# A change to a kernel

A Trainium2 kernel in Tile for eight cores. Each change is traced through the code before it is run; then its result is given, and at the end why.

## The kernel

This version passes the check below. Lines that stand in the diff are not repeated here, as marked.

~~~python
import ml_dtypes
import numpy as np
import concourse.tile as tile
from concourse import mybir
F32 = mybir.dt.float32
BF16 = mybir.dt.bfloat16
I32 = mybir.dt.int32
AF = mybir.ActivationFunctionType
ALU = mybir.AluOpType
AX = mybir.AxisListType
P = 128
T = 4
H = 16
NE = 8
FT = 4
SCALE = 8.0 ** -0.5
LN_EPS = 1e-5
# ... lines 18 to 23 stand in the diff
    ident = np.eye(P, dtype=np.float32)
    p = np.arange(P)
    mask = np.zeros((P, 4, P), np.float32)
    for j in range(4):
        mask[(p // 8) % 4 == j, j, :] = 1.0
    return np.concatenate([ident, mask.reshape(P, 4 * P)], axis=1).astype(ml_dtypes.bfloat16)
def kernel(tc, ins, outs):
    nc = tc.nc
    out = outs[0]
    x_in = ins["L0_attn_encodings"]
    cst_d = nc.inline_tensor(_consts(), name="kconsts")
# ... lines 35 to 71 stand in the diff
        nc.sync.dma_start(out=w1[:, 3, :], in_=ins["L1_attn_Wo"][:, :])
# ... lines 73 to 290 stand in the diff
~~~

## The check

Each version is built for the chip and then run in the instruction-level simulator with its race detector on. The run must end, and the outputs must be finite and agree with the reference within bounds. A version can fail by a data race, a semaphore race, a deadlock, NaN or inf, wrong values, a read of memory that it has not written, or a refusal by the build. The simulator fills memory that was never written with NaN and refuses most reads of bytes that still belong to an earlier tile. Tile gives a tile its slot at its first write; tiles of one tag take their slots in the order in which the code first writes them, while other ready work may be reordered; a deadlock over slots is found when the kernel is built.

## Change 1, to the kernel above

~~~diff
--- before.py
+++ after.py
@@ -18,6 +18,7 @@
 DEN_EPS = 1e-8
 EXP_SET = "natural_log_exp_and_others"
 GROUP = [list(range(8))]
+MB = 3
 def input_shard_spec():
     return {"L0_attn_encodings": (("core_a", "core_b", "hbm"), None, None)}
 def _consts():
@@ -35,37 +36,34 @@
     import contextlib
     with contextlib.ExitStack() as ctx:
         cp = ctx.enter_context(tc.sbuf_pool(name="cp", bufs=1))
-        wk = ctx.enter_context(tc.sbuf_pool(name="wk", bufs=2))
-        pp = ctx.enter_context(tc.sbuf_pool(name="pp", bufs=6))
+        wk = ctx.enter_context(tc.sbuf_pool(name="wk", bufs=4))
+        pp = ctx.enter_context(tc.sbuf_pool(name="pp", bufs=7))
         ps_s = ctx.enter_context(tc.psum_pool(name="ps_s", bufs=2))
         ps_v = ctx.enter_context(tc.psum_pool(name="ps_v", bufs=1))
-        ps_a = ctx.enter_context(tc.psum_pool(name="ps_a", bufs=1))
-        ps_m = ctx.enter_context(tc.psum_pool(name="ps_m", bufs=2))
+        ps_m = ctx.enter_context(tc.psum_pool(name="ps_m", bufs=MB))
+        ctx.enter_context(tc.manual_schedule())
         def ct(name, shape, dt=BF16):
             return cp.tile(shape, dt, name=name)
         xb = ct("xb", [P, T, P])
         nc.sync.dma_start(out=xb[:], in_=x_in[0].rearrange("(t p) d -> p t d", p=P))
+        w0 = ct("w0", [P, 4, P])
+        nc.sync.dma_start(out=w0[:, 0:3, :], in_=ins["L0_attn_attn_w"].rearrange("(c p) i -> p c i", p=P))
         cst = ct("cst", [P, 5 * P])
         nc.sync.dma_start(out=cst[:], in_=cst_d[:, :])
         ident = cst[:, 0:P]
-        maskrep = cst[:, P:]
-        w0 = ct("w0", [P, 4, P])
-        aw = ins["L0_attn_attn_w"].rearrange("(h c d) i -> c h d i", h=H, c=3)
-        for c in range(3):
-            nc.sync.dma_start(out=w0[:, c, :], in_=aw[c])
-        nc.sync.dma_start(out=w0[:, 3, :], in_=ins["L0_attn_out_w"][:, :])
-        ab = ct("ab", [P, 3])
-        abv = ins["L0_attn_attn_b"].rearrange("(h c d) -> c h d", h=H, c=3)
-        for c in range(3):
-            nc.sync.dma_start(out=ab[:, c : c + 1], in_=abv[c])
+        mask3 = cst[:, P:].rearrange("p (j q) -> p j q", j=4)
+        brow = ct("brow", [1, 9 * P])
+        def row(name):
+            return ins[name].rearrange("(o n) -> o n", o=1)
+        nc.sync.dma_start(out=brow[:, 0 : 3 * P], in_=row("L0_attn_attn_b"))
         wfc = ct("wfc", [P, T, P])
         nc.sync.dma_start(out=wfc[:], in_=ins["L0_ffn_w_fc"].rearrange("(t p) d -> p t d", p=P))
+        nc.sync.dma_start(out=brow[:, 3 * P : 7 * P], in_=row("L0_ffn_b_fc"))
         wpj = ct("wpj", [P, 4 * P])
         nc.sync.dma_start(out=wpj[:], in_=ins["L0_ffn_w_proj"][:, :])
-        brow = ct("brow", [1, 6 * P])
-        nc.sync.dma_start(out=brow[:, 0 : 4 * P], in_=ins["L0_ffn_b_fc"].rearrange("(o n) -> o n", o=1))
-        nc.sync.dma_start(out=brow[:, 4 * P : 5 * P], in_=ins["L0_ffn_b_proj"].rearrange("(o n) -> o n", o=1))
-        nc.sync.dma_start(out=brow[:, 5 * P :], in_=ins["L0_attn_out_b"].rearrange("(o n) -> o n", o=1))
+        nc.sync.dma_start(out=w0[:, 3, :], in_=ins["L0_attn_out_w"][:, :])
+        nc.sync.dma_start(out=brow[:, 7 * P : 8 * P], in_=row("L0_ffn_b_proj"))
+        nc.sync.dma_start(out=brow[:, 8 * P :], in_=row("L0_attn_out_b"))
         w1 = ct("w1", [P, 4, P])
         nc.sync.dma_start(out=w1[:, 0, :], in_=ins["L1_attn_Wq"][:, :])
         nc.sync.dma_start(out=w1[:, 1:3, :], in_=ins["L1_attn_Wkv"].rearrange("(c p) d -> p c d", p=P))
@@ -73,218 +71,485 @@
         wg = ct("wg", [P, NE, FT * P])
         wu = ct("wu", [P, NE, FT * P])
         wd = ct("wd", [P, NE, FT, P])
-        nc.gpsimd.dma_start(out=wg[:], in_=ins["L1_ffn_Wg"].rearrange("e d f -> d e f"))
-        nc.gpsimd.dma_start(out=wu[:], in_=ins["L1_ffn_Wu"].rearrange("e d f -> d e f"))
-        nc.gpsimd.dma_start(out=wd[:], in_=ins["L1_ffn_Wd"].rearrange("e (p c) d -> p e c d", c=FT))
+        nc.sync.dma_start(out=wu[:], in_=ins["L1_ffn_Wu"].rearrange("e d f -> d e f"))
+        nc.sync.dma_start(out=wg[:], in_=ins["L1_ffn_Wg"].rearrange("e d f -> d e f"))
+        nc.sync.dma_start(out=wd[:], in_=ins["L1_ffn_Wd"].rearrange("e (p c) d -> p e c d", c=FT))
         nc.scalar.preload_act_table_set(EXP_SET)
         epst = ct("epst", [P, 1], F32)
         nc.vector.memset(epst[:], LN_EPS)
-        ones = ct("ones", [P, P])
+        ones = ct("ones", [P, 4 * P])
         nc.vector.memset(ones[:], 1.0)
-        def transpose4(dst, srcs, eng):
-            n = len(srcs)
-            pt = ps_m.tile([P, 2 * 512], BF16, name="pt", tag="m")
+        one1 = ones[0:1, 0:P]
+        held = [0]
+        def mtile(name, dt=F32):
+            held[0] += 1
+            assert held[0] <= MB, name
+            return ps_m.tile([P, 512 if dt == F32 else 1024], dt, name=name, tag="m")
+        def mfree():
+            held[0] -= 1
+        def room(k=1):
+            return held[0] + k <= MB
+        bg = []
+        def add(prio, gen):
+            bg.append([prio, len(bg), gen])
+            bg.sort(key=lambda g: (g[0], g[1]))
+        def slot(width=3):
+            for g in list(bg[:width]):
+                try:
+                    next(g[2])
+                except StopIteration:
+                    bg.remove(g)
+        def drain(pred):
+            n = 0
+            while not pred():
+                slot(4)
+                n += 1
+                assert n < 2000
+        done = set()
+        def transposes(pt, srcs):
             for i, s in enumerate(srcs):
                 nc.tensor.transpose(pt[:, i * P : (i + 1) * P], s, ident)
-            if eng == "act":
-                nc.scalar.copy(dst, pt[:, 0 : n * P])
-            else:
-                nc.vector.tensor_copy(dst, pt[:, 0 : n * P])
         def quant_scale(src3, nb, nm):
-            am = wk.tile([P, nb], F32, name=f"am_{nm}", tag="am")
+            am = wk.tile([P, nb], F32, name=f"am_{nm}", tag="am", bufs=4)
             nc.vector.tensor_reduce(am[:], src3, axis=AX.X, op=ALU.max, apply_absolute_value=True)
+            yield
             nc.vector.tensor_scalar(am[:], am[:], 2.0**-126, None, op0=ALU.max)
             ai = am[:].bitcast(I32)
+            yield
             nc.vector.tensor_scalar(ai, ai, 0x7F800000, None, op0=ALU.bitwise_and)
-            mg = wk.tile([P, nb], F32, name=f"mg_{nm}", tag="mg")
+            yield
+            mg = wk.tile([P, nb], F32, name=f"mg_{nm}", tag="mg", bufs=4)
             nc.vector.tensor_scalar(mg[:], am[:], 1.5 * 2.0**20, None, op0=ALU.mult)
+            yield
             return mg
-        def quant(dst3, src3, nb, nm, eng):
-            mg = quant_scale(src3, nb, nm)
+        def quant(dst3, src3, nb, nm, e1, e2):
+            mg = yield from quant_scale(src3, nb, nm)
             mb = mg[:].unsqueeze(2).broadcast_to([P, nb, 32])
-            tmp = wk.tile([P, nb, 32], F32, name=f"qt_{nm}", tag="qt")
-            eng.tensor_tensor(tmp[:], src3, mb, op=ALU.add)
-            eng.tensor_tensor(dst3, tmp[:], mb, op=ALU.subtract)
+            tmp = wk.tile([P, nb, 32], F32, name=f"qt_{nm}", tag="qt", bufs=4)
+            e1.tensor_tensor(tmp[:], src3, mb, op=ALU.add)
+            yield
+            e2.tensor_tensor(dst3, tmp[:], mb, op=ALU.subtract)
+            yield
         def b32(ap):
             return ap.rearrange("p (b k) -> p b k", k=32)
-        def ln_stats(srcs, nm):
-            n = len(srcs)
-            mv = wk.tile([P, n, 2], F32, name=f"mv_{nm}", tag="mv")
-            for i, s in enumerate(srcs):
-                st = wk.tile([P, 6], F32, name=f"st_{nm}{i}", tag="st")
-                nc.vector.bn_stats(st[:], s)
-                nc.vector.bn_aggr(mv[:, i, :], st[:])
-            rs = wk.tile([P, n], F32, name=f"rs_{nm}", tag="rs")
-            nc.scalar.activation(rs[:], mv[:, :, 1], AF.Ln, bias=epst[:])
-            nc.scalar.activation(rs[:], rs[:], AF.Exp, scale=-0.5)
-            return mv, rs
-        mv0, rs0 = ln_stats([xb[:, t, :] for t in range(T)], "l0")
-        xn = ct("xn", [P, T, P], F32)
-        xnb = ct("xnb", [P, T, P])
-        for t in range(T):
-            nc.vector.tensor_scalar(xn[:, t, :], xb[:, t, :], mv0[:, t, 0:1], rs0[:, t : t + 1], op0=ALU.subtract, op1=ALU.mult)
-        nc.vector.tensor_copy(xnb[:], xn[:])
+        def flat(t3):
+            return t3[:].rearrange("p c d -> p (c d)")
+        def bn(src, mv, nm):
+            st = wk.tile([P, 6], F32, name=f"st_{nm}", tag="st", bufs=4)
+            nc.vector.bn_stats(st[:], src)
+            nc.vector.bn_aggr(mv, st[:])
         w0T = ct("w0T", [P, 4, P])
-        transpose4(w0T[:].rearrange("p c d -> p (c d)"), [w0[:, c, :] for c in range(4)], "act")
-        wfq = ct("wfq", [P, T, P])
-        quant(b32(wfq[:].rearrange("p t d -> p (t d)")), b32(wfc[:].rearrange("p t d -> p (t d)")), 16, "wf", nc.gpsimd)
-        wpq = ct("wpq", [P, 4 * P])
-        quant(b32(wpq[:]), b32(wpj[:]), 16, "wp", nc.gpsimd)
-        wfT = ct("wfT", [P, T * P])
-        transpose4(wfT[:], [wfq[:, c, :] for c in range(4)], "act")
-        wpT = ct("wpT", [P, 4, P])
-        transpose4(wpT[:].rearrange("p c d -> p (c d)"), [wpq[:, c * P : (c + 1) * P] for c in range(4)], "act")
         w1T = ct("w1T", [P, 4, P])
-        transpose4(w1T[:].rearrange("p c d -> p (c d)"), [w1[:, c, :] for c in range(4)], "act")
+        wTs = [w0T, w1T]
         xnT = [ct(f"xnT{l}", [P, T * P]) for l in range(2)]
-        transpose4(xnT[0][:], [xnb[:, t, :] for t in range(T)], "dve")
         kT = [ct(f"kT{l}", [P, T * P]) for l in range(2)]
         qm = [ct(f"qm{l}", [P, T, 4 * P]) for l in range(2)]
         va = [ct(f"va{l}", [P, T, H * 9]) for l in range(2)]
         for l in range(2):
             nc.gpsimd.memset(va[l][:], 1.0)
-        def qkv(l, t0, nt, wT):
-            n = nt * P
-            sl = slice(t0 * P, t0 * P + n)
-            pk = ps_m.tile([P, 512], F32, name=f"pk{l}_{t0}", tag="m")
-            nc.tensor.matmul(pk[:, 0:n], wT[:, 1, :], xnT[l][:, sl], start=True, stop=True)
+        xn = ct("xn", [P, T, P], F32)
+        xnb = ct("xnb", [P, T, P])
+        xq = ct("xq", [P, T * P])
+        xqT = ct("xqT", [P, T * P])
+        wfq = ct("wfq", [P, T, P])
+        wfT = ct("wfT", [P, T * P])
+        wpq = ct("wpq", [P, 4 * P])
+        wpT = ct("wpT", [P, 4, P])
+        hg = ct("hg", [P, T, 512], F32)
+        xres = ct("xres", [P, T, P], F32)
+        x1 = ct("x1", [P, T, P], F32)
+        y1 = ct("y1", [P, T, P], F32)
+        rec = ct("rec", [P, 2, T, H], F32)
+        qb = brow[0:1, 0 : 3 * P].rearrange("o (h c d) -> o c h d", h=H, c=3)
+        def mm_k(l, t, n):
+            pk = mtile(f"pk{l}_{t}")
+            sl = slice(t * P, (t + n) * P)
             if l == 0:
-                nc.vector.tensor_scalar(kT[l][:, sl], pk[:, 0:n], ab[:, 1:2], None, op0=ALU.add)
-            else:
-                nc.vector.tensor_copy(kT[l][:, sl], pk[:, 0:n])
-            pq = ps_m.tile([P, 512], F32, name=f"pq{l}_{t0}", tag="m")
-            nc.tensor.matmul(pq[:, 0:n], wT[:, 0, :], xnT[l][:, sl], start=True, stop=True)
-            for t in range(nt):
-                pqb = pq[:, t * P : (t + 1) * P].unsqueeze(1).broadcast_to([P, 4, P])
-                mk = maskrep.rearrange("p (j q) -> p j q", j=4)
-                o = qm[l][:, t0 + t, :].rearrange("p (j q) -> p j q", j=4)
+                nc.tensor.matmul(pk[:, 0 : n * P], bq2[0:1, P : 2 * P], ones[0:1, 0 : n * P], start=True, stop=False)
+            nc.tensor.matmul(pk[:, 0 : n * P], wTs[l][:, 1, :], xnT[l][:, sl], start=l == 1, stop=True)
+            return pk
+        def mm_q(l, t, n):
+            pq = mtile(f"pq{l}_{t}")
+            sl = slice(t * P, (t + n) * P)
+            if l == 0:
+                nc.tensor.matmul(pq[:, 0 : n * P], bq2[0:1, 0:P], ones[0:1, 0 : n * P], start=True, stop=False)
+            nc.tensor.matmul(pq[:, 0 : n * P], wTs[l][:, 0, :], xnT[l][:, sl], start=l == 1, stop=True)
+            return pq
+        def mm_v(l, t, n):
+            pv = mtile(f"pvv{l}_{t}")
+            for i in range(n):
+                o = pv[:, i * P : (i + 1) * P]
                 if l == 0:
-                    nc.vector.scalar_tensor_tensor(o, pqb, ab[:, 0:1], mk, op0=ALU.add, op1=ALU.mult)
-                else:
-                    nc.vector.tensor_tensor(o, pqb, mk, op=ALU.mult)
-            pv = ps_m.tile([P, 512], F32, name=f"pvv{l}_{t0}", tag="m")
-            for t in range(nt):
-                nc.tensor.matmul(pv[:, t * P : (t + 1) * P], xnT[l][:, (t0 + t) * P : (t0 + t + 1) * P], wT[:, 2, :], start=True, stop=True)
-            o = va[l][:, t0 : t0 + nt, :].rearrange("p t (h e) -> p (t h) e", e=9)[:, :, 0:8]
-            nc.vector.tensor_copy(o, pv[:, 0:n].rearrange("p (th e) -> p th e", e=8))
-        qkv(0, 0, T, w0T)
-        xq = ct("xq", [P, T * P])
-        quant(b32(xq[:]), b32(xn[:].rearrange("p t d -> p (t d)")), 16, "xq", nc.vector)
-        xqT = ct("xqT", [P, T * P])
-        transpose4(xqT[:], [xq[:, t * P : (t + 1) * P] for t in range(T)], "dve")
-        hg = ct("hg", [P, T, 512], F32)
-        for t in range(T):
-            pf = ps_m.tile([P, 512], F32, name=f"pf{t}", tag="m")
-            nc.tensor.matmul(pf[:], xqT[:, t * P : (t + 1) * P], wfT[:], start=True, stop=False)
-            nc.tensor.matmul(pf[:], ones[0:1, :], brow[0:1, 0 : 4 * P], start=False, stop=True)
-            nc.scalar.activation(hg[:, t, :], pf[:], AF.Gelu)
-        bvr = ct("bvr", [P, P])
-        nc.vector.tensor_scalar(bvr[:], ones[:], ab[:, 2:3], None, op0=ALU.mult)
-        pb = ps_m.tile([P, 512], F32, name="pb", tag="m")
-        nc.tensor.matmul(pb[:, 0:P], bvr[:], w0T[:, 3, :], start=True, stop=False)
-        nc.tensor.matmul(pb[:, 0:P], ones[0:1, :], brow[0:1, 4 * P : 5 * P], start=False, stop=False)
-        nc.tensor.matmul(pb[:, 0:P], ones[0:1, :], brow[0:1, 5 * P :], start=False, stop=True)
-        bbc = ct("bbc", [P, P], F32)
-        nc.vector.tensor_copy(bbc[:], pb[:, 0:P])
-        xres = ct("xres", [P, T, P], F32)
-        for t in range(T):
-            nc.gpsimd.tensor_tensor(xres[:, t, :], xb[:, t, :], bbc[:], op=ALU.add)
-        def ffn_back(t):
+                    nc.tensor.matmul(o, one1, bq2[0:1, 2 * P :], start=True, stop=False)
+                nc.tensor.matmul(o, xnT[l][:, (t + i) * P : (t + i + 1) * P], wTs[l][:, 2, :], start=l == 1, stop=True)
+            return pv
+        def ev_k(l, t, n, pk, eng):
+            dst = kT[l][:, t * P : (t + n) * P]
+            eng(dst, pk[:, 0 : n * P])
+            mfree()
+        def ev_q(l, t, pq, i):
+            pqb = pq[:, i * P : (i + 1) * P].unsqueeze(1).broadcast_to([P, 4, P])
+            nc.vector.tensor_tensor(qm[l][:, t + i, :].rearrange("p (j q) -> p j q", j=4), pqb, mask3, op=ALU.mult)
+        def ev_v(l, t, n, pv, eng):
+            o = va[l][:, t : t + n, :].rearrange("p t (h e) -> p (t h) e", e=9)[:, :, 0:8]
+            eng(o, pv[:, 0 : n * P].rearrange("p (th e) -> p th e", e=8))
+            mfree()
+        dve_copy = nc.vector.tensor_copy
+        act_copy = nc.scalar.copy
+        bq2 = ct("bq2", [1, 3 * P])
+        mv0 = ct("mv0", [P, T, 2], F32)
+        rs0 = ct("rs0", [P, T], F32)
+        nc.gpsimd.tensor_copy(bq2[:].rearrange("o (c h d) -> o c h d", c=3, h=H), qb)
+        pw = mtile("pw0", BF16)
+        transposes(pw, [w0[:, c, :] for c in range(3)])
+        bn(xb[:, 0, :], mv0[:, 0, :], "x0")
+        nc.scalar.activation(rs0[:, 0:1], mv0[:, 0:1, 1], AF.Ln, bias=epst[:])
+        nc.scalar.activation(rs0[:, 0:1], rs0[:, 0:1], AF.Exp, scale=-0.5)
+        for t in range(1, T):
+            bn(xb[:, t, :], mv0[:, t, :], f"x{t}")
+        nc.scalar.activation(rs0[:, 1:], mv0[:, 1:, 1], AF.Ln, bias=epst[:])
+        nc.scalar.activation(rs0[:, 1:], rs0[:, 1:], AF.Exp, scale=-0.5)
+        nc.scalar.copy(w0T[:, 0:3, :].rearrange("p c (h d) -> p c h d", h=H), pw[:, 0 : 3 * P].rearrange("p (h c d) -> p c h d", h=H, c=3))
+        mfree()
+        def ln0(dst, t):
+            nc.vector.tensor_scalar(dst[:, t, :], xb[:, t, :], mv0[:, t, 0:1], rs0[:, t : t + 1], op0=ALU.subtract, op1=ALU.mult)
+        ln0(xnb, 0)
+        px = mtile("px0", BF16)
+        transposes(px, [xnb[:, 0, :]])
+        act_copy(xnT[0][:, 0:P], px[:, 0:P])
+        mfree()
+        ln0(xnb, 1)
+        q0, k0 = mm_q(0, 0, 1), mm_k(0, 0, 1)
+        ev_q(0, 0, q0, 0)
+        mfree()
+        ev_k(0, 0, 1, k0, act_copy)
+        v0 = mm_v(0, 0, 1)
+        ev_v(0, 0, 1, v0, act_copy)
+        def g_qkv0(t, n):
+            for i in range(n):
+                if t + i > 1:
+                    ln0(xnb, t + i)
+            yield
+            while not room():
+                yield
+            px = mtile(f"px{t}", BF16)
+            transposes(px, [xnb[:, t + i, :] for i in range(n)])
+            yield
+            dve_copy(xnT[0][:, t * P : (t + n) * P], px[:, 0 : n * P])
+            mfree()
+            yield
+            while not room(2):
+                yield
+            pq, pk = mm_q(0, t, n), mm_k(0, t, n)
+            yield
+            for i in range(n):
+                ev_q(0, t, pq, i)
+                yield
+            mfree()
+            ev_k(0, t, n, pk, dve_copy)
+            done.add(("qk0", t))
+            yield
+            while not room():
+                yield
+            pv = mm_v(0, t, n)
+            yield
+            ev_v(0, t, n, pv, dve_copy)
+            for i in range(n):
+                done.add(("qkv0", t + i))
+        def g_xq():
+            for t in range(T):
+                ln0(xn, t)
+                yield
+            yield from quant(b32(xq[:]), b32(flat(xn)), 16, "xq", nc.vector, nc.vector)
+            while not room():
+                yield
+            px = mtile("pxq", BF16)
+            transposes(px, [xq[:, t * P : (t + 1) * P] for t in range(T)])
+            yield
+            dve_copy(xqT[:], px[:, 0 : 4 * P])
+            mfree()
+            done.add("xq")
+        def g_wf():
+            yield from quant(b32(flat(wfq)), b32(flat(wfc)), 16, "wf", nc.gpsimd, nc.gpsimd)
+            yield
+            while not room():
+                yield
+            px = mtile("pwf", BF16)
+            transposes(px, [wfq[:, c, :] for c in range(4)])
+            yield
+            dve_copy(wfT[:], px[:, 0 : 4 * P])
+            mfree()
+            done.add("wf")
+        def g_res():
+            while not room():
+                yield
+            pb = mtile("pb")
+            nc.tensor.matmul(pb[:, 0:P], one1, brow[0:1, 7 * P : 8 * P], start=True, stop=False)
+            nc.tensor.matmul(pb[:, 0:P], one1, brow[0:1, 8 * P :], start=False, stop=True)
+            yield
+            bbc = ct("bbc", [P, P], F32)
+            dve_copy(bbc[:], pb[:, 0:P])
+            mfree()
+            yield
+            for t in range(T):
+                nc.gpsimd.tensor_tensor(xres[:, t, :], xb[:, t, :], bbc[:], op=ALU.add)
+                yield
+            done.add("res")
+        def g_wT(src, dst, key):
+            while not room():
+                yield
+            px = mtile(f"p{key}", BF16)
+            transposes(px, src)
+            yield
+            dve_copy(dst, px[:, 0 : len(src) * P])
+            mfree()
+            done.add(key)
+        def g_wp():
+            yield from quant(b32(wpq[:]), b32(wpj[:]), 16, "wp", nc.gpsimd, nc.gpsimd)
+            yield
+            yield from g_wT([wpq[:, c * P : (c + 1) * P] for c in range(4)], flat(wpT), "wp")
+        def g_ffn(t):
             hq = wk.tile([P, 512], BF16, name=f"hq{t}", tag="hq")
-            quant(b32(hq[:]), b32(hg[:, t, :]), 16, f"h{t}", nc.vector)
+            yield from quant(b32(hq[:]), b32(hg[:, t, :]), 16, f"h{t}", nc.vector, nc.vector)
+            while not (room() and "wp" in done and "res" in done):
+                yield
+            px = mtile(f"phT{t}", BF16)
+            transposes(px, [hq[:, c * P : (c + 1) * P] for c in range(4)])
+            yield
             hT = wk.tile([P, 512], BF16, name=f"hT{t}", tag="hT")
-            transpose4(hT[:], [hq[:, c * P : (c + 1) * P] for c in range(4)], "dve")
-            pj = ps_m.tile([P, 512], F32, name=f"pj{t}", tag="m")
+            dve_copy(hT[:], px[:, 0 : 4 * P])
+            mfree()
+            yield
+            while not room():
+                yield
+            pj = mtile(f"pj{t}")
             for c in range(4):
                 nc.tensor.matmul(pj[:, 0:P], hT[:, c * P : (c + 1) * P], wpT[:, c, :], start=(c == 0), stop=(c == 3))
+            yield
             nc.vector.tensor_tensor(xres[:, t, :], pj[:, 0:P], xres[:, t, :], op=ALU.add)
-        den = ct("den", [P, 2, T, H], F32)
-        rec = ct("rec", [P, 2, T, H], F32)
-        def attention(l, t):
-            pv = ps_v.tile([P, 512], F32, name=f"pv{l}_{t}", tag="pv")
-            order = [t] + list(range(t))
-            first = True
-            for n, kt in enumerate(order):
-                for u in range(2):
-                    sc = ps_s.tile([P, 2, 512], F32, name=f"sc{l}_{t}_{kt}_{u}", tag="sc")
-                    for ii in range(2):
-                        r = slice(32 * (2 * u + ii), 32 * (2 * u + ii) + 32)
-                        nc.tensor.matmul(sc[:, ii, :], kT[l][r, kt * P : (kt + 1) * P], qm[l][r, t, :], start=True, stop=True)
-                    pe = pp.tile([P, 2, 512], BF16, name=f"pe{l}_{t}_{kt}_{u}", tag="pe")
-                    nc.scalar.activation(pe[:], sc[:], AF.Exp, scale=SCALE)
-                    if kt == t:
-                        pe3 = pe[:].rearrange("p a (j q) -> p (a j) q", q=P)
-                        nc.gpsimd.affine_select(pe3, pe3, pattern=[[0, 8], [1, P]], compare_op=ALU.is_ge, fill=0.0, base=0, channel_multiplier=-1)
-                    for ii in range(2):
-                        for j in range(4):
-                            h = 4 * (2 * u + ii) + j
-                            last = n == len(order) - 1 and h == H - 1
-                            nc.tensor.matmul(pv[:, h * 9 : h * 9 + 9], pe[:, ii, j * P : (j + 1) * P], va[l][:, kt, h * 9 : h * 9 + 9], start=first, stop=last, skip_group_check=True)
-                            first = False
+            mfree()
+            done.add(("ffn", t))
+        pvt = {}
+        def norm(l, t):
+            pv = pvt.pop((l, t))
             p9 = pv[:, 0 : H * 9].rearrange("p (h e) -> p h e", e=9)
-            dsl, rsl = den[:, l, t, :], rec[:, l, t, :]
-            nc.vector.tensor_copy(dsl, p9[:, :, 8])
+            rsl = rec[:, l, t, :]
             if l == 1:
-                nc.vector.scalar_tensor_tensor(dsl, dsl, DEN_EPS, dsl, op0=ALU.mult, op1=ALU.add)
-            nc.vector.reciprocal(rsl, dsl)
+                dsl = wk.tile([P, H], F32, name=f"den{t}", tag="den")
+                nc.vector.tensor_copy(dsl[:], p9[:, :, 8])
+                nc.vector.scalar_tensor_tensor(dsl[:], dsl[:], DEN_EPS, dsl[:], op0=ALU.mult, op1=ALU.add)
+                nc.vector.reciprocal(rsl, dsl[:])
+            else:
+                nc.vector.reciprocal(rsl, p9[:, :, 8])
             o = wk.tile([P, P], BF16, name=f"ao{l}_{t}", tag="ao")
             nc.vector.tensor_tensor(o[:].rearrange("p (h e) -> p h e", e=8), p9[:, :, 0:8], rsl.unsqueeze(2).broadcast_to([P, H, 8]), op=ALU.mult)
+            return o
+        def g_chain(l, t, o):
+            while not room():
+                yield
+            px = mtile(f"poT{l}{t}", BF16)
+            transposes(px, [o[:]])
+            yield
             oT = wk.tile([P, P], BF16, name=f"aoT{l}_{t}", tag="aoT")
-            transpose4(oT[:], [o[:]], "dve")
-            return oT
-        nc.scalar.preload_act_table_set(EXP_SET)
-        x1 = ct("x1", [P, T, P], F32)
-        def mid(t):
-            oT = attention(0, t)
-            pa = ps_a.tile([P, 512], F32, name=f"pa0_{t}", tag="pa")
-            nc.tensor.matmul(pa[:, 0:P], oT[:], w0T[:, 3, :], start=True, stop=True)
+            dve_copy(oT[:], px[:, 0:P])
+            mfree()
+            yield
+            while not (room() and ("ow" if l == 0 else "w1") in done and (l == 1 or ("ffn", t) in done)):
+                yield
+            pa = mtile(f"pa{l}{t}")
+            nc.tensor.matmul(pa[:, 0:P], oT[:], wTs[l][:, 3, :], start=True, stop=True)
+            yield
+            if l == 1:
+                nc.vector.tensor_tensor(y1[:, t, :], pa[:, 0:P], x1[:, t, :], op=ALU.add)
+                mfree()
+                done.add(("y1", t))
+                return
             nc.vector.tensor_tensor(x1[:, t, :], pa[:, 0:P], xres[:, t, :], op=ALU.add)
-            mv, rs = ln_stats([x1[:, t, :]], f"l1_{t}")
+            mfree()
+            mv = wk.tile([P, 2], F32, name=f"mv1_{t}", tag="mv1")
+            bn(x1[:, t, :], mv[:], f"y{t}")
+            yield
+            rs = wk.tile([P, 1], F32, name=f"rs1_{t}", tag="rs1")
+            nc.scalar.activation(rs[:], mv[:, 1:2], AF.Ln, bias=epst[:])
+            yield
+            nc.scalar.activation(rs[:], rs[:], AF.Exp, scale=-0.5)
+            yield
             xn1 = wk.tile([P, P], BF16, name=f"xn1_{t}", tag="xn1")
-            nc.vector.tensor_scalar(xn1[:], x1[:, t, :], mv[:, 0, 0:1], rs[:, 0:1], op0=ALU.subtract, op1=ALU.mult)
-            transpose4(xnT[1][:, t * P : (t + 1) * P], [xn1[:]], "dve")
-            qkv(1, t, 1, w1T)
-        for t in range(T):
-            ffn_back(t)
-            mid(t)
-        y1 = ct("y1", [P, T, P], F32)
-        for t in range(T):
-            oT = attention(1, t)
-            pa = ps_a.tile([P, 512], F32, name=f"pa1_{t}", tag="pa")
-            nc.tensor.matmul(pa[:, 0:P], oT[:], w1T[:, 3, :], start=True, stop=True)
-            nc.vector.tensor_tensor(y1[:, t, :], pa[:, 0:P], x1[:, t, :], op=ALU.add)
+            nc.vector.tensor_scalar(xn1[:], x1[:, t, :], mv[:, 0:1], rs[:], op0=ALU.subtract, op1=ALU.mult)
+            yield
+            while not (room() and "w1" in done):
+                yield
+            px = mtile(f"px1{t}", BF16)
+            transposes(px, [xn1[:]])
+            yield
+            dve_copy(xnT[1][:, t * P : (t + 1) * P], px[:, 0:P])
+            mfree()
+            done.add(("xn1T", t))
+            yield
+            while not room(2):
+                yield
+            pq, pk = mm_q(1, t, 1), mm_k(1, t, 1)
+            yield
+            ev_q(1, t, pq, 0)
+            mfree()
+            ev_k(1, t, 1, pk, dve_copy)
+            done.add(("qk1", t))
+            yield
+            while not room():
+                yield
+            pv = mm_v(1, t, 1)
+            yield
+            ev_v(1, t, 1, pv, dve_copy)
+            done.add(("qkv1", t))
+            for u in PRE:
+                add(30 + t, g_upre(t, u))
+        upre = {}
+        PRE = (1, 3)
+        def mm_gate(dst, w, e, t):
+            we = w[:, e, :].rearrange("p (f c) -> p c f", c=FT)
+            xt = xnT[1][:, t * P : (t + 1) * P]
+            for c in range(FT):
+                nc.tensor.matmul(dst[:, c * P : (c + 1) * P], we[:, c, :], xt, start=True, stop=True)
+        def g_upre(t, u):
+            up = ct(f"upre{t}_{u}", [P, 2, 512])
+            for ii in range(2):
+                while not room():
+                    yield
+                pu = mtile(f"pu{t}_{u}_{ii}")
+                mm_gate(pu, wu, 2 * u + ii, t)
+                yield
+                dve_copy(up[:, ii, :], pu[:])
+                mfree()
+                yield
+            upre[(t, u)] = up
+        units = []
+        for l in range(2):
+            for t in range(T):
+                for n, kt in enumerate([t] + list(range(t))):
+                    for u in range(2):
+                        units.append((l, t, kt, u))
+        def qk(unit):
+            l, t, kt, u = unit
+            drain(lambda: (l, t) == (0, 0) or (f"qk{l}", t) in done or (f"qkv{l}", t) in done)
+            sc = ps_s.tile([P, 2, 512], F32, name=f"sc{l}_{t}_{kt}_{u}", tag="sc")
+            for ii in range(2):
+                r = slice(32 * (2 * u + ii), 32 * (2 * u + ii) + 32)
+                nc.tensor.matmul(sc[:, ii, :], kT[l][r, kt * P : (kt + 1) * P], qm[l][r, t, :], start=True, stop=True)
+            return sc
+        left = {}
+        for un in units:
+            left[un[:2]] = left.get(un[:2], 0) + 1
+        def pv_mm(unit, pe):
+            l, t, kt, u = unit
+            drain(lambda: (l, t) == (0, 0) or (f"qkv{l}", t) in done)
+            first = (l, t) not in pvt
+            if first:
+                pvt[(l, t)] = ps_v.tile([P, 512], F32, name=f"pv{l}_{t}", tag="pv")
+            pv = pvt[(l, t)]
+            left[(l, t)] -= 1
+            for ii in range(2):
+                for j in range(4):
+                    h = 4 * (2 * u + ii) + j
+                    nc.tensor.matmul(pv[:, h * 9 : h * 9 + 9], pe[:, ii, j * P : (j + 1) * P], va[l][:, kt, h * 9 : h * 9 + 9], start=first, stop=left[(l, t)] == 0 and ii == 1 and j == 3, skip_group_check=True)
+                    first = False
+            if left[(l, t)] == 0:
+                o = norm(l, t)
+                add(t if l == 0 else 20 + t, g_chain(l, t, o))
+        add(10, g_qkv0(1, 1))
+        add(11, g_xq())
+        add(12, g_wf())
+        add(13, g_qkv0(2, 2))
+        add(14, g_wT([w0[:, 3, :]], w0T[:, 3, :], "ow"))
+        add(15, g_wp())
+        add(15, g_res())
+        add(16, g_wT([w1[:, c, :] for c in range(4)], flat(w1T), "w1"))
+        def gelu_phase():
+            drain(lambda: "xq" in done and "wf" in done and held[0] == 0)
+            for t in range(T):
+                pf = ps_m.tile([P, 512], F32, name=f"pf{t}", tag="m")
+                nc.tensor.matmul(pf[:], one1, brow[0:1, 3 * P : 7 * P], start=True, stop=False)
+                nc.tensor.matmul(pf[:], xqT[:, t * P : (t + 1) * P], wfT[:], start=False, stop=True)
+                nc.scalar.activation(hg[:, t, :], pf[:], AF.Gelu)
+                add(17, g_ffn(t))
+            nc.scalar.preload_act_table_set(EXP_SET)
+        pend = []
+        nxt = qk(units[0])
+        for n, un in enumerate(units):
+            if un == (0, 2, 2, 0):
+                gelu_phase()
+            sc = nxt
+            if n + 1 < len(units):
+                nxt = qk(units[n + 1])
+            l, t, kt, u = un
+            pe = pp.tile([P, 2, 512], BF16, name=f"pe{l}_{t}_{kt}_{u}", tag="pe")
+            nc.scalar.activation(pe[:], sc[:], AF.Exp, scale=SCALE)
+            age = 1
+            if kt == t:
+                pe3 = pe[:].rearrange("p a (j q) -> p (a j) q", q=P)
+                nc.gpsimd.affine_select(pe3, pe3, pattern=[[0, 8], [1, P]], compare_op=ALU.is_ge, fill=0.0, base=0, channel_multiplier=-1)
+                age = 3
+            slot()
+            pend.append((n + age, un, pe))
+            for p in [p for p in pend if p[0] <= n]:
+                pend.remove(p)
+                pv_mm(p[1], p[2])
+            slot()
         every = [ct(f"ev{t}", [P, 8, P]) for t in range(T)]
         outv = out.rearrange("r (t p) d -> t p r d", p=P)
-        def moe(t):
-            py = ps_a.tile([P, 512], F32, name=f"py{t}", tag="pa")
-            xt = xnT[1][:, t * P : (t + 1) * P]
-            for u in range(NE // 2):
-                gp = ps_s.tile([P, 2, 512], F32, name=f"gp{t}_{u}", tag="sc")
-                ups = []
+        munits = [(t, u) for t in range(T) for u in range(NE // 2)]
+        def gate(unit):
+            t, u = unit
+            drain(lambda: ("xn1T", t) in done)
+            gp = ps_s.tile([P, 2, 512], F32, name=f"gp{t}_{u}", tag="sc")
+            for ii in range(2):
+                mm_gate(gp[:, ii, :], wg, 2 * u + ii, t)
+            return gp
+        pys = {}
+        def down(unit, hh):
+            t, u = unit
+            if t not in pys:
+                pys[t] = ps_v.tile([P, 512], F32, name=f"py{t}", tag="pv")
+            py = pys[t]
+            for ii in range(2):
+                e = 2 * u + ii
+                for c in range(FT):
+                    nc.tensor.matmul(py[:, 0:P], hh[:, ii, c * P : (c + 1) * P], wd[:, e, c, :], start=(e == 0 and c == 0), stop=(e == NE - 1 and c == FT - 1))
+            if u == NE // 2 - 1:
+                drain(lambda: ("y1", t) in done)
+                ob = wk.tile([P, P], BF16, name=f"ob{t}", tag="ob", bufs=4)
+                nc.vector.tensor_tensor(ob[:], py[:, 0:P], y1[:, t, :], op=ALU.add)
+                with tc.collective(replica_groups=GROUP, shared_outs=[every[t][:]], sems=1) as cc:
+                    (recv,) = cc.sems
+                    cc.remote_dma_broadcast_einops(every[t][:], ob[:], remote_sem=recv, repeat="R p f -> S p R f")
+                    cc.wait_inc(recv, 16, acquire=[every[t][:]])
+                nc.sync.dma_start(out=outv[t], in_=every[t][:])
+        for p in list(pend):
+            slot()
+            pv_mm(p[1], p[2])
+        nxt = gate(munits[0])
+        prev = None
+        for n, un in enumerate(munits):
+            t, u = un
+            gp = nxt
+            sg = wk.tile([P, 2, 512], BF16, name=f"sg{t}_{u}", tag="sg", bufs=3)
+            nc.scalar.activation(sg[:], gp[:], AF.Silu)
+            if n + 1 < len(munits):
+                nxt = gate(munits[n + 1])
+            slot()
+            hh = wk.tile([P, 2, 512], BF16, name=f"hh{t}_{u}", tag="hh", bufs=3)
+            if u in PRE:
+                drain(lambda: (t, u) in upre)
+                nc.vector.tensor_tensor(flat(hh), flat(sg), flat(upre[(t, u)]), op=ALU.mult)
+            else:
                 for ii in range(2):
-                    e = 2 * u + ii
-                    wge = wg[:, e, :].rearrange("p (f c) -> p c f", c=FT)
-                    for c in range(FT):
-                        nc.tensor.matmul(gp[:, ii, c * P : (c + 1) * P], wge[:, c, :], xt, start=True, stop=True)
-                sg = wk.tile([P, 2, 512], BF16, name=f"sg{t}_{u}", tag="sg", bufs=3)
-                nc.scalar.activation(sg[:], gp[:], AF.Silu)
-                for ii in range(2):
-                    e = 2 * u + ii
-                    wue = wu[:, e, :].rearrange("p (f c) -> p c f", c=FT)
-                    up = ps_m.tile([P, 512], F32, name=f"up{t}_{e}", tag="m")
-                    for c in range(FT):
-                        nc.tensor.matmul(up[:, c * P : (c + 1) * P], wue[:, c, :], xt, start=True, stop=True)
-                    hh = wk.tile([P, 512], BF16, name=f"hh{t}_{e}", tag="hh", bufs=3)
-                    nc.vector.tensor_tensor(hh[:], sg[:, ii, :], up[:], op=ALU.mult)
-                    for c in range(FT):
-                        nc.tensor.matmul(py[:, 0:P], hh[:, c * P : (c + 1) * P], wd[:, e, c, :], start=(e == 0 and c == 0), stop=(e == NE - 1 and c == FT - 1))
-            ob = wk.tile([P, P], BF16, name=f"ob{t}", tag="ob", bufs=4)
-            nc.vector.tensor_tensor(ob[:], py[:, 0:P], y1[:, t, :], op=ALU.add)
-            return ob
-        for t in range(T):
-            ob = moe(t)
-            with tc.collective(replica_groups=GROUP, shared_outs=[every[t][:]], sems=1) as cc:
-                (recv,) = cc.sems
-                cc.remote_dma_broadcast_einops(every[t][:], ob[:], remote_sem=recv, repeat="R p f -> S p R f")
-                cc.wait_inc(recv, 16, acquire=[every[t][:]])
-            nc.sync.dma_start(out=outv[t], in_=every[t][:])
+                    drain(lambda: room())
+                    up = mtile(f"up{t}_{u}_{ii}")
+                    mm_gate(up, wu, 2 * u + ii, t)
+                    nc.vector.tensor_tensor(hh[:, ii, :], sg[:, ii, :], up[:], op=ALU.mult)
+                    mfree()
+            if prev is not None:
+                down(*prev)
+            slot()
+            prev = (un, hh)
+        down(*prev)
+        assert not bg, bg
~~~

### Trace

1. Hunks in order.
   - Header: adds `MB = 3`.
   - Pools: `wk` 2→4, `pp` 6→7, `ps_a` dropped, `ps_m` 2→3, `manual_schedule` entered.
   - Loads: `w0` chunks load as plain rows, bias rows go into `brow` [1, 9P], expert weights move to the sync queue.
   - Helpers: `mtile`/`mfree`/`room` count tag `m`. `bg`, `slot` and `drain` step generators.
   - Quantisers become generators (tags `am`, `mg`, `qt`, bufs 4).
   - Layer 0 prologue is rewritten with `bq2`, and the attention loop gets lookahead and `pend`.
   - `g_chain`, `g_ffn`, `g_upre` and `gelu_phase` are added. The MoE loop uses `gate`/`down`, with the output `py` on tag `pv`.

2. PSUM space. `sc` is [P,2,512] F32, which is 2 banks, times 2 slots = 4. `pv` takes 1 and `m` takes 3. Total 8 of 8. SBUF additions include `upre` 8×2048 B, two more slots on several `wk` tags, the wider `hh` tiles and one more `pe` of 2048 B. The three expert weights are 8 KiB each, so the total stays far below about 208 KiB.

3. Weight layout. Row r of `attn_w` is h*24+c*8+d. `pw` column c'*128+p is exactly row r after the transposes. The evacuation reads `"p (h c d) -> p c h d"` and writes `w0T` as (h d) within c. Both shapes are [P,3,16,8], so they match the old `aw[c]` order. `bq2` permutes the bias identically on one partition.

4. Biases. For q, `bq2[0:1, 0:P]` as lhsT with `ones` as rhs gives bias[m] in every column. The second matmul has `start=l == 1`, false for layer 0, so it accumulates. For v, `one1` as lhsT broadcasts the row to tokens. In `mm_v` with n=2 the second group's start clears the bank's bits, but group 0 has already finished and data is not cleared. The value bias formerly passed through `bvr` and the output weight. Layer 0 normalises exactly by the sum, so adding it to v is equivalent, and `pb` correctly keeps only the 7P and 8P rows.

5. Tag `m`. Does any request find three live tiles whose releases come later in the code? `mtile` asserts `held <= 3`, and each `mfree` follows the evacuation. Prologue: pw 1→0, px 1→0, q0 and k0 2→0, v0 1→0. The layer 0 and 1 q/k pairs wait for `room(2)`. The `pf` tiles bypass the count, but `gelu_phase` requires `held[0] == 0`, and each Gelu is written before the next `pf`. Generators blocked on `done` keys hold no `m` tile, so zero is reachable. Closed.

6. Can `drain` stall, with four blocked generators at the front? Units 0 and 1 are diagonal, age 3, popped at n=3 and 4, so chain(0,0) is added at n=4 and soon waits for `("ffn", 0)`. xq and wf advance from the start and finish before or in the Gelu drain at n=6. chain(0,1) appears at n=6 and chain(0,2) at n=12. Three blocked chains then fill `slot(3)`, so ffn0 stands still. At n=19, `qk(units[20])` = (1,0,0,0) drains with width 4. Its fourth place serves any leftover of wp, res and w1 (priority 15, 16), then ffn0. chain(0,0) then runs to `("qk1", 0)`. chain(0,3) is added only at n=20, when chain(0,0) no longer depends on ffn. Afterwards the front is chains 1, 2, 3 and ffn2, again with a live fourth place. The 2000-step assert is not reached.

7. Layer 1 and the tail. chain(1,t) has priority 20+t, below ffn at 17, and `g_upre` has 30+t. Up to three upre generators can hold tiles. One or two newly added chains leave at least two of them within width 4, and these release on their next step. `drain(lambda: room())` is therefore met. `("y1", t)` and `(t, u) in upre` are drained before use, so the generators end and `assert not bg` holds.

8. Tag `pv`, one slot. Layer 0 t=0 pops at 3, 4. t=1: units 2 and 4 pop at 5, units 3 and 5 at 6. t=2 starts at 9 and ends at 12. t=3 starts at 15 and ends at 20. Layer 1 t=0 pops at 23, 24, and t=1 starts at 25. No two tokens' `pv` overlap, and `norm` is written right after the last pop. The final unit 39 is flushed before `down` first writes `py`. `py` 0 is read by `ob` before `py` 1 begins.

9. Accumulation in `pv`. Only the first matmul has start; it clears the whole 2 KiB bank on four quadrants. Every other 9-column range finds clear bits and overwrites, then accumulates. The order of `kt` does not matter. The Trainium skill's PSUM page describes this one-first-flag idiom for disjoint columns.

10. Tags `sc`, `pe`. `qk(n+1)` needs the slot of n-1, whose Exp is already written. At n=6 `nxt` is live over the Gelu phase and the other slot is free. `gate(n+1)` follows `sg` of n. At most four or five `pe` tiles live in seven. `hh` overlaps only its predecessor, with bufs 3.

11. Other `wk` tags. `am`/`mg`/`qt`: xq and wf, then wp, then at most four ffn, never over four at once. `ao` is transposed as soon as there is room; `aoT` waits in four slots for chains 0 to 3. aoT1_0 is first written at n≥24, after chain(0,0) has used aoT0_0. Closed.

12. Reads before writes in trace order. `qk` for t=2 waits for `("qk0", 2)`, which covers both tokens, and t=3 uses `("qkv0", 3)`. `pv_mm` waits for `("qkv0", t)`. `xnb` 0 and 1 are written in the prologue, 2 and 3 in `g_qkv0`. ffn waits for "wp" and "res"; chain 0 for "ow"; layer 1 for "w1". `gate` waits for `("xn1T", t)`. Each read has an earlier writer.

13. Operand rules. GpSimd touches only SBUF (`bq2`, quantisers, `xres`, memset, select). The reciprocal and each tensor_tensor take at most one PSUM tensor. The upre product is SBUF only. Moving `wu`, `wg`, `wd` to sync would be refused if it cast, since cast is SWDGE only per the Trainium skill's DMA page. The other weights already go by sync into BF16 tiles in the passing kernel; the dtype of these three is not printed. This stays a small open risk.

14. Collective. `every[t]` is distinct per t, with one sem per collective, the same wait of 16 and the output DMA after it. All cores issue them in order t=0..3. Any extra effect of `manual_schedule` is not visible.

15. Weighing. No fault follows from the lines. The riskiest new point is the hand-counted reuse of tag `m`, closed by `assert held[0] <= MB` with `held[0] == 0` before Gelu. The bf16 rounding of `upre` is one more rounding of the kind `sg` already has. The forecast is a pass.

Verdict before the run: it passes the check (chance of passing: 77 in 100).

### Result

The version passed the check.

## Why change 1 passed

A near version deadlocked:

~~~text
concourse.bass_interp.DeadlockException: Deadlock detected!
Tile aoT0_2_538 (needed by I-539, InstTensorCopy from kernel.py::354) is waiting for a slot of tag 'aoT' of pool 'wk' (bufs=2); all of that tag's slots are held by aoT0_0_351, aoT0_1_429.
If the tiles on a line above must be live at the same time, raise bufs= for their tag or give some of them another tag.
Core 0, ins I-615, InstTensorTensor from kernel.py::129 deadlocked waiting for instruction I-539, InstTensorCopy from kernel.py::354 to start in instruction I-615
Core 0, ins I-616, InstTensorTensor from kernel.py::131 deadlocked waiting for instruction I-615, InstTensorTensor from kernel.py::129 to complete in instruction I-616
[cut]
~~~

From that version to this one:

~~~diff
--- before.py
+++ after.py
@@ -37,5 +37,5 @@
     with contextlib.ExitStack() as ctx:
         cp = ctx.enter_context(tc.sbuf_pool(name="cp", bufs=1))
-        wk = ctx.enter_context(tc.sbuf_pool(name="wk", bufs=2))
+        wk = ctx.enter_context(tc.sbuf_pool(name="wk", bufs=4))
         pp = ctx.enter_context(tc.sbuf_pool(name="pp", bufs=7))
         ps_s = ctx.enter_context(tc.psum_pool(name="ps_s", bufs=2))
~~~

The place most easily broken is tag `aoT` of pool `wk`. In `g_chain` the copy `dve_copy(oT[:], px[:, 0:P])` is written first. Only afterwards does the chain block on `("ffn", t) in done` before the matmul that reads `oT[:]`. Under `tc.manual_schedule()` the engines keep the written order, so a waiting chain holds its `aoT` slot while later chains write theirs.

The first three layer-0 chains are added before any `g_ffn` has finished, and `slot(3)` gives its turns to the lowest priorities, 0 to 2, which are exactly these chains. Three `aoT` tiles are therefore written before the matmul that would read the first.

With `bufs=2` the message shows that: `aoT0_2_538` waits while `aoT0_0_351` and `aoT0_1_429` hold both slots. I-539, the copy, cannot start, and I-615 and I-616, the add and subtract of a quantiser, stand behind it. Likely these belong to `g_ffn`, behind whose transposes and matmuls the holders' readers are written, which closes the cycle; the printed part does not name that pair.

`wk` with `bufs=4` gives each of the four layer-0 tokens its own slot. The first layer-1 `aoT` comes only after chain (0,0) has gone on to its q and k matmuls, so a slot has a reader already written.

On a chip. No chip run of this version is shown, and a pass in the simulator leaves that open.

The trace in hindsight. The forecast was right. Step 6 found three chains blocked on `("ffn", t)`, and step 11 closed the risk with "`aoT` waits in four slots for chains 0 to 3", which is the real cause. Its "never over four at once" for `am`, `mg` and `qt` also holds: `slot` and `drain` step at most the first four generators, so a quantiser begins only when at most three unfinished generators stand ahead of it. Step 15 called tag `m` the riskiest new point; the near version broke at tag `aoT` instead. No step's conclusion is contradicted by the code. The passing build settles the doubt in step 13 about the dtype of `wu`, `wg` and `wd`, and the one in step 14 about `manual_schedule`. Both had rested on lines or behaviour not printed.

To carry over. When generators are interleaved into a fixed written order, count for each pool tag how many tiles are first written before the first one's last reader is written, above all where a generator can block between the two; if that reader stands behind work held up by the waiting write, cover that count with `bufs=` or give some of the tiles another tag.
